# A change to a kernel

A Trainium2 kernel in raw Bass. Each change is traced through the code before it is run; then its result is given, and at the end why.

## The inputs

From the reference program:

~~~python
kernel_name = 'mk_vit_tower_postln_d1_tok_img1024_r4_6b3ebd'
~~~

The reference program's inputs, by name, type and shape:

~~~text
x: float32 [16, 3, 96, 96]
L0_tok_W_lin: float32 [256, 768]
L0_tok_b_lin: float32 [256]
L0_tok_class_token: float32 [1, 1, 256]
L0_tok_position_embeddings: float32 [1, 37, 256]
L0_attn_Wq: float32 [256, 1024]
L0_attn_Wk: float32 [256, 1024]
L0_attn_Wv: float32 [256, 512]
L0_attn_Wa: float32 [256, 8]
L0_attn_Wb: float32 [256, 8]
L0_attn_Wg: float32 [256, 512]
L0_attn_Wo: float32 [512, 256]
L0_attn_A_log: float32 [8]
L0_attn_dt_bias: float32 [8]
L0_attn_conv_q: float32 [1024, 4]
L0_attn_conv_k: float32 [1024, 4]
L0_attn_conv_v: float32 [512, 4]
L0_attn_o_norm_w: float32 [64]
L0_ffn_weight_q: int8 [256, 256]
L0_ffn_weight_scale: float32 [256]
L0_ffn_bias: float32 [256]
~~~

## The kernel

This version passes the check below. Parts that the changes do not touch are left out, as marked.

~~~python
from contextlib import ExitStack
import numpy as np
import concourse.bass as bass
from concourse import mybir
F32 = mybir.dt.float32
BF16 = mybir.dt.bfloat16
I8 = mybir.dt.int8
I32 = mybir.dt.int32
ALU = mybir.AluOpType
ACT = mybir.ActivationFunctionType
AX = mybir.AxisListType
P = 128
NSEQ, T = 16, 37
NCP = NSEQ // 2
SEAT = 64
NTOK = NSEQ * T
HSEQ = NSEQ // 2
HTOK = HSEQ * T
D = 256
DC = D // P
NF = 6
NPATCH = T - 1
HPATCH = HSEQ * NPATCH
H, KD, VD = 8, 128, 64
NPAIR = H // 2
NCH = 2 * H
KS = 4
ROWS = SEAT + T
XW = 2 * T
BETA_ROW = 32
EPS_NORM2 = 1e-12
EPS_RMS = 1e-5
EPS_LN = 1e-5
EPS_Q = 1e-6
EULER = float(np.e)
MAGIC = 12582912.0
WARM = 8
CUTS = (0, 8, 18, 28, T)
FIRST_STEP = T - 1
OUT_ROWS = ((28, T), (18, 28), (8, 18), (0, 8))
NOUT = len(OUT_ROWS)
PIECES = ((0, 512), (512, NTOK))
FIRST_PIECES = ((0, HTOK), (HTOK, 512), (512, NTOK))
N_FIRST = 13 + NOUT
N_ZEROED = N_FIRST + 3
NT = 5
TAIL = NTOK - (NT - 1) * P
GROUPS = ((0, 1), (2, 3), (4,))
NG = len(GROUPS)
LN_STEPS = tuple(2 * len(g) + 1 for g in GROUPS)
Q_STEPS = tuple(len(g) + 2 for g in GROUPS)
def rows_of(n):
    return P if n < NT - 1 else TAIL
def group_of(n):
    return n // 2
def vit_layer(nc, xT, wlin, wq, wk, wv, wg, wab, wo, pos, vecs, taps, adt, onw, idn, wffn, fvec, out):
    with ExitStack() as ctx:
        def sb(name, shape, dt=F32):
            return ctx.enter_context(nc.sbuf_tensor(name, shape, dt))
        def bank2(name):
            return ctx.enter_context(nc.psum_tensor(name, [P, 2, 512], F32))
        def sem(name):
            return ctx.enter_context(nc.semaphore(name))
        def scratch(name, shape):
            return nc.dram_tensor(name, shape, F32, kind="Internal").ap()
        z_rows = scratch("z_rows", (BETA_ROW + H, NTOK))
        e_rows = scratch("e_rows", (H, P, NCP * XW))
        w_rows = [scratch(f"w_rows{j}", (P, hi - lo, T)) for j, (lo, hi) in enumerate(OUT_ROWS)]
        x_sb = sb("x_sb", [P, 2, NF, HPATCH])
        wlin_sb = sb("wlin_sb", [P, NF, D])
        ident = sb("ident", [P, P])
        pos_sb = sb("pos_sb", [P, DC, T])
        vec_sb = sb("vec_sb", [P, 2, DC])
        tap_sb = sb("tap_sb", [P, NPAIR * 5 * KS])
        wab_sb = sb("wab_sb", [P, DC, BETA_ROW + H])
        adt_sb = sb("adt_sb", [P, 2])
        onw_sb = sb("onw_sb", [P, 1])
        wkq_sb = sb("wkq_sb", [P, 2, NPAIR, DC, 2 * KD])
        wv_sb = sb("wv_sb", [P, NPAIR, DC, 2 * VD])
        wg_sb = sb("wg_sb", [P, NPAIR, DC, 2 * VD])
        wo_sb = sb("wo_sb", [P, NPAIR, D])
        wf8 = sb("wf8", [P, DC * D // 4], I32)
        wf = sb("wf", [P, DC, D], BF16)
        fv_sb = sb("fv_sb", [P, 2, D])
        idb16 = sb("idb16", [P, P], BF16)
        hT = sb("hT", [P, DC, NTOK])
        clsp = sb("clsp", [P, DC])
        posb = sb("posb", [P, DC, NPATCH])
        conv = [sb(f"conv{j}", [P, NTOK]) for j in range(3)]
        KQ = sb("KQ", [P, H, NSEQ, 2, T])
        squares = sb("squares", [P, H, NTOK])
        qsq = [squares[:, j, :] for j in range(H)]
        e_sb = [sb(f"e_sb{j}", [P, NCP * XW]) for j in range(3)]
        z_sb = sb("z_sb", [BETA_ROW + H, NTOK])
        za, zb, zabs, ztanh, btanh, zpos, alpha_pos, alpha_neg, alpha_row, beta = [
            sb(n, [P, T]) for n in ("za", "zb", "zabs", "ztanh", "btanh", "zpos", "alpha_pos", "alpha_neg", "alpha_row", "beta")]
        expA = sb("expA", [P, 1])
        euler = sb("euler", [P, 1])
        silu_warm = sb("silu_warm", [P, 1])
        diag = sb("diag", [P, T * T])
        dec = sb("dec", [P, T * T])
        X = sb("X", [P, T, 2, T])
        n2c, rk2, cs, nk, rn = [sb(n, [P, T]) for n in ("n2c", "rk2", "cs", "nk", "rn")]
        tmp = sb("tmp", [P, 19 * 18])
        Ls = sb("Ls", [P, T, T])
        half_c = sb("half_c", [P, 1])
        Wout = [sb(f"Wout{j}", [P, hi - lo, T]) for j, (lo, hi) in enumerate(OUT_ROWS)]
        Wt = sb("Wt", [ROWS, NCP, H, T])
        xv = sb("xv", [P, NTOK])
        v_conv = [conv[(NCH + p) % 3] for p in range(3)] + [sb("v_conv3", [P, NTOK])]
        vT = [sb(f"vT{j}", [P, NSEQ * SEAT]) for j in range(2)]
        Vt = wkq_sb[:, :, :, :, :].rearrange("p a b c d -> p (a b c d)").rearrange("p (q n c) -> p q n c", q=NPAIR, c=P)
        ones = sb("ones", [P, VD])
        blk = sb("blk", [P, P])
        nqe = x_sb[:, :, :, :].rearrange("p a f n -> p (a f n)")[:, 0:NPAIR * NTOK].rearrange("p (q t) -> p q t", t=NTOK)
        gateT = sb("gateT", [P, NPAIR, NTOK])
        norm_tiles = squares[:, NPAIR:2 * NPAIR, :].rearrange("p q (x t) -> p (q x) t", x=2)
        osq = [norm_tiles[:, j, :] for j in range(2)]
        rs_o = [norm_tiles[:, 2 + j, :] for j in range(6)]
        OT = squares[:, 0:NPAIR, :]
        mq_bias = sb("mq_bias", [P, 1])
        q_bias = sb("q_bias", [P, 1])
        mhalf_c = sb("mhalf_c", [P, 4])
        kq_flat = KQ[:, :, :, :, :].rearrange("p h n x t -> p (h n x t)")
        def tiles_in(j):
            return kq_flat[:, j * NT * D:(j + 1) * NT * D].rearrange("p (n d) -> p n d", d=D)
        h1, h1b, hr, f2, x2, res = [tiles_in(j) for j in range(6)]
        alpha = wlin_sb[:, :, :].rearrange("p j d -> p (j d)")[:, 0:T * T].rearrange("p (s t) -> p s t", t=T)
        wlin_flat = wlin_sb[:, :, :].rearrange("p j d -> p (j d)").bitcast(BF16)
        hq = wlin_flat[:, 0:NT * D].rearrange("p (n d) -> p n d", d=D)
        hqT = wlin_flat[:, NT * D:2 * NT * D].rearrange("p (n c t) -> p n c t", c=DC, t=P)
        st1 = sb("st1", [P, NT, 6])
        mv1 = sb("mv1", [P, NT, 2])
        rs1 = sb("rs1", [P, NT])
        amax = sb("amax", [P, NT])
        qs = sb("qs", [P, NT])
        rqs = sb("rqs", [P, NT])
        st2 = sb("st2", [P, NT, 6])
        mv2 = sb("mv2", [P, NT, 2])
        ve = sb("ve", [P, 2, NT])
        rs2 = sb("rs2", [P, NT])
        nm1 = sb("nm1", [P, NT])
        nmr = sb("nmr", [P, NT])
        warm = sb("warm", [P, 512], BF16)
        PB = [bank2(f"PB{j}") for j in range(3)]
        SC = bank2("SC")
        def flat(j):
            return PB[j][:, :, :].rearrange("p a b -> p (a b)")[:, 0:NTOK]
        BANK = [PB[j][:, x, :] for j in range(3) for x in range(2)] + [SC[:, 0, :]]
        PX = [BANK[max(n - 1, 0)][0:rows_of(n), (n == 1) * D:(n == 1) * D + D] for n in range(NT)]
        PF = PX
        PO = BANK[4:7]
        PSS = SC[:, 1, 0:HTOK]
        PQT = [PO[group_of(n)].bitcast(BF16)[:, (n % 2) * DC * P:(n % 2 + 1) * DC * P].rearrange("p (c t) -> p c t", c=DC)[:, :, 0:rows_of(n)]
               for n in range(NT)]
        small_loaded = sem("small_loaded")
        patch_loaded = [sem(f"patch_loaded{j}") for j in range(NF)]
        late_patch_loaded = [sem(f"late_patch_loaded{j}") for j in range(NF)]
        wk_loaded = [sem(f"wk_loaded{p}") for p in range(NPAIR)]
        wq_loaded = [sem(f"wq_loaded{p}") for p in range(NPAIR)]
        ident_loaded = sem("ident_loaded")
        wv_loaded = sem("wv_loaded")
        wg_loaded = sem("wg_loaded")
        tail_loaded = sem("tail_loaded")
        zeroed = sem("zeroed")
        warm_zeroed = sem("warm_zeroed")
        patch_done = sem("patch_done")
        h_step = sem("h_step")
        z_done = sem("z_done")
        z_copied = sem("z_copied")
        z_stored = sem("z_stored")
        z_loaded = sem("z_loaded")
        alpha_zeroed = sem("alpha_zeroed")
        adt_exp = sem("adt_exp")
        z_step = sem("z_step")
        zpos_made = sem("zpos_made")
        zabs_made = sem("zabs_made")
        alpha_act = sem("alpha_act")
        alpha_pool = sem("alpha_pool")
        beta_dve = sem("beta_dve")
        decay_scanned = sem("decay_scanned")
        proj_done = sem("proj_done")
        conv0_made = sem("conv0_made")
        tapped = sem("tapped")
        silu_done = sem("silu_done")
        scores_done = sem("scores_done")
        e_copied = sem("e_copied")
        e_stored = [sem(f"e_stored{x}") for x in range(2)]
        x_loaded = sem("x_loaded")
        qsq_made = sem("qsq_made")
        solve_pre = sem("solve_pre")
        decayed = sem("decayed")
        solve_step = sem("solve_step")
        nk_made = sem("nk_made")
        rn_made = sem("rn_made")
        wout_made = [sem(f"wout_made{j}") for j in range(NOUT)]
        w_stored = [sem(f"w_stored{j}") for j in range(NOUT)]
        w_last = sem("w_last")
        w_early = sem("w_early")
        unit_done = sem("unit_done")
        unit_taken = sem("unit_taken")
        v_tapped = sem("v_tapped")
        xv_copied = sem("xv_copied")
        l_scaled = sem("l_scaled")
        v_silu = sem("v_silu")
        vtrans_done = sem("vtrans_done")
        v_copied = sem("v_copied")
        o_done = sem("o_done")
        osq_made = sem("osq_made")
        ss_done = sem("ss_done")
        ssn_made = sem("ssn_made")
        rsl_made = sem("rsl_made")
        rs_made = sem("rs_made")
        og_made = sem("og_made")
        ot_made = sem("ot_made")
        wo_ready = sem("wo_ready")
        ffn_weights_made = sem("ffn_weights_made")
        x1_done = sem("x1_done")
        ln1_step = [sem(f"ln1_step{g}") for g in range(NG)]
        rs1_made = sem("rs1_made")
        nm1_made = sem("nm1_made")
        h1_made = sem("h1_made")
        h1b_made = sem("h1b_made")
        q_step = [sem(f"q_step{g}") for g in range(NG)]
        hr_made = sem("hr_made")
        hq_made = sem("hq_made")
        qT_done = sem("qT_done")
        hqT_made = sem("hqT_made")
        ffn_done = sem("ffn_done")
        scaled_made = sem("scaled_made")
        x2_made = [sem(f"x2_made{g}") for g in range(NG)]
        ln2_step = [sem(f"ln2_step{g}") for g in range(NG)]
        rs2_made = sem("rs2_made")
        nmr_made = sem("nmr_made")
        res_made = sem("res_made")
        late_res_made = sem("late_res_made")
        alpha_spread = sem("alpha_spread")
        stored = sem("stored")
        def by_parity(x):
            return x.rearrange("p (n s t) -> p s n t", s=2, t=T)
        W_READS = 16 * 2 * (NOUT - 1)
        block = ctx.enter_context(nc.Block())
        def steps_before(s):
            return 2 * (FIRST_STEP - s)
        def x_read(q, h, par):
            return q.dma_start(X[par * SEAT + h:par * SEAT + SEAT:H, :, :, :].rearrange("p s x t -> p s (x t)"),
                               e_rows[h][par * SEAT:par * SEAT + T, :].rearrange("s (n c) -> n s c", c=XW))
        def w_read(q, j, par):
            lo, hi = OUT_ROWS[j]
            return q.dma_start(Wt[par * SEAT + lo:par * SEAT + hi, :, :, :].rearrange("s n h t -> s (n h) t"),
                               w_rows[j][par * SEAT:(par + 1) * SEAT, :, :].rearrange("p s t -> s p t"))
        @block.sync
        def _(sp):
            for j in range(NF):
                sp.dma_start(x_sb[:, 0, j, :], xT[0, j]).then_inc(patch_loaded[j], 16)
                sp.dma_start(wlin_sb[:, j, :], wlin[j]).then_inc(patch_loaded[j], 16)
            for j in range(NF):
                sp.dma_start(x_sb[:, 1, j, :], xT[1, j]).then_inc(late_patch_loaded[j], 16)
            for p in range(NPAIR):
                sp.dma_start(wkq_sb[:, 0, p, :, :], wk[p]).then_inc(wk_loaded[p], 16)
                sp.dma_start(wkq_sb[:, 1, p, :, :], wq[p]).then_inc(wq_loaded[p], 16)
            sp.dma_start(ident[:, :], idn).then_inc(ident_loaded, 16)
            sp.dma_start(wv_sb[:, :, :, :], wv).then_inc(wv_loaded, 16)
            sp.wait_ge(z_copied, 1)
            sp.dma_start(z_rows, z_sb[:, :]).then_inc(z_stored, 16)
            sp.wait_ge(z_stored, 16)
            for par in range(2):
                p = slice(par * SEAT, (par + 1) * SEAT)
                for row, z in ((0, za), (BETA_ROW, zb)):
                    sp.dma_start(z[p, :], z_rows[row:row + H, :].rearrange("h (n x t) -> x n h t", x=2, t=T)[par]).then_inc(z_loaded, 16)
            sp.dma_start(wg_sb[:, :, :, :], wg).then_inc(wg_loaded, 16)
            sp.dma_start(wo_sb[:, :, :], wo).then_inc(tail_loaded, 16)
            sp.dma_start(wf8[:, :], wffn).then_inc(tail_loaded, 16)
            sp.dma_start(fv_sb[:, :, :], fvec.unsqueeze(0).broadcast_to([P, 2, D])).then_inc(tail_loaded, 16)
            sp.dma_start(onw_sb[:, :], onw).then_inc(tail_loaded, 16)
            for h in range(H + 1):
                if h < H:
                    sp.wait_ge(e_copied, h + 1)
                    sp.dma_start(e_rows[h], e_sb[h % 3][:, :]).then_inc(e_stored[h % 2], 16)
                if h > 0:
                    sp.wait_ge(e_stored[(h - 1) % 2], 16 * ((h - 1) // 2 + 1))
                    for par in range(2):
                        x_read(sp, h - 1, par).then_inc(x_loaded, 16)
            for j in range(NOUT):
                sp.wait_ge(wout_made[j], 1)
                sp.dma_start(w_rows[j], Wout[j][:, :, :]).then_inc(w_stored[j], 16)
                sp.wait_ge(w_stored[j], 16)
                if j < NOUT - 1:
                    for par in range(2):
                        w_read(sp, j, par).then_inc(w_early, 16)
                else:
                    w_read(sp, j, 0).then_inc(w_last, 16)
            sp.wait_ge(res_made, 2)
            sp.dma_start(out[0:2 * P, :].rearrange("(n p) d -> p n d", p=P), res[:, 0:2, :]).then_inc(stored, 16)
            sp.wait_ge(late_res_made, 2)
            sp.dma_start(out[2 * P:4 * P, :].rearrange("(n p) d -> p n d", p=P), res[:, 2:4, :]).then_inc(stored, 16)
            sp.wait_ge(late_res_made, 3)
            sp.dma_start(out[4 * P:NTOK, :], res[0:TAIL, 4, :]).then_inc(stored, 16)
            sp.wait_ge(stored, 16 * 3)
        @block.gpsimd
        def _(gp):
            gp.memset(diag[:, :], 0.0).then_inc(zeroed, 1)
            for j in range(2):
                gp.memset(vT[j][:, :].rearrange("p (n s) -> p n s", s=SEAT)[:, :, T:], 0.0).then_inc(zeroed, 1)
            gp.memset(ones[:, :], 1.0).then_inc(zeroed, 1)
            gp.memset(blk[:, :], 0.0).then_inc(zeroed, 1)
            for j in range(NOUT):
                gp.memset(Wout[j][:, :, :], 0.0).then_inc(zeroed, 1)
            gp.memset(mq_bias[:, :], -EPS_NORM2 * EPS_RMS).then_inc(zeroed, 1)
            gp.memset(q_bias[:, :], EPS_NORM2 * EPS_RMS).then_inc(zeroed, 1)
            gp.memset(mhalf_c[:, :], -0.5).then_inc(zeroed, 1)
            gp.memset(half_c[:, :], 0.5).then_inc(zeroed, 1)
            gp.memset(euler[:, :], EULER).then_inc(zeroed, 1)
            gp.memset(mv1[:, :, :], 0.0).then_inc(zeroed, 1)
            gp.memset(mv2[:, :, :], 0.0).then_inc(zeroed, 1)
            gp.memset(amax[:, :], 1.0).then_inc(zeroed, 1)
            gp.wait_ge(zeroed, N_FIRST)
            gp.memset(diag[:, 0:T * T:T + 1], 1.0).then_inc(zeroed, 1)
            for h in range(2):
                gp.wait_ge(zeroed, N_FIRST + 1 + h)
                gp.memset(blk[h * VD:(h + 1) * VD, h * VD:(h + 1) * VD], 1.0 / VD).then_inc(zeroed, 1)
            def square_q(h):
                gp.wait_ge(silu_done, 2 * h + 2)
                q = KQ[:, h, :, 1, :]
                gp.tensor_tensor(qsq[h].rearrange("p (n t) -> p n t", t=T), q, q, ALU.mult).then_inc(qsq_made, 1)
            def decays():
                gp.wait_ge(small_loaded, 16 * 5)
                gp.tensor_tensor(expA[:, :], euler[:, :], adt_sb[:, 0:1], ALU.pow).then_inc(adt_exp, 1)
                gp.wait_ge(alpha_act, 2)
                gp.tensor_scalar(ztanh[:, :], ztanh[:, :], 0.5, 0.5, ALU.mult, ALU.add).then_inc(alpha_pool, 1)
                gp.wait_ge(alpha_pool, 1)
                gp.wait_ge(adt_exp, 1)
                gp.tensor_tensor(alpha_neg[:, :], ztanh[:, :], expA[:, :].broadcast_to([P, T]), ALU.pow).then_inc(alpha_pool, 1)
                gp.wait_ge(zpos_made, 1)
                gp.tensor_tensor(alpha_pos[:, :], euler[:, :].broadcast_to([P, T]), zpos[:, :], ALU.pow).then_inc(alpha_pool, 1)
                gp.wait_ge(alpha_pool, 3)
                gp.tensor_tensor(alpha_row[:, :], alpha_neg[:, :], alpha_pos[:, :], ALU.mult).then_inc(alpha_pool, 1)
            def row_norm():
                gp.wait_ge(solve_pre, 3)
                gp.tensor_tensor(nk[:, :], n2c[:, :], half_c[:, :].broadcast_to([P, T]), ALU.pow).then_inc(nk_made, 1)
                gp.wait_ge(nk_made, 1)
                gp.tensor_tensor(rn[:, :], cs[:, :], nk[:, :], ALU.mult).then_inc(rn_made, 1)
            def row_out(j):
                lo, hi = OUT_ROWS[j]
                t0 = max(c for c in CUTS if c <= lo)
                gp.wait_ge(rn_made, 1)
                gp.wait_ge(zeroed, N_ZEROED)
                gp.wait_ge(solve_step, steps_before(lo))
                gp.tensor_tensor(Wout[j][:, :, t0:], X[:, lo:hi, 1, t0:], rn[:, lo:hi].unsqueeze(2).broadcast_to([P, hi - lo, T - t0]),
                                 ALU.mult).then_inc(wout_made[j], 1)
            gp.wait_ge(zeroed, N_ZEROED)
            gp.wait_ge(patch_done, 2 * DC)
            gp.memset(alpha[:, :, 0:1], 0.0).then_inc(alpha_zeroed, 1)
            decays()
            for h in range(H):
                square_q(h)
            row_norm()
            for j in range(NOUT - 1):
                row_out(j)
            gp.wait_ge(tail_loaded, 16 * 4)
            def deviation(g, norm):
                step, rs, made = ((ln1_step, rs1, rs1_made), (ln2_step, rs2, rs2_made))[norm]
                t = slice(GROUPS[g][0], GROUPS[g][-1] + 1)
                gp.wait_ge(step[g], LN_STEPS[g])
                gp.tensor_tensor(rs[:, t], ve[:, norm, t], mhalf_c[:, 0:len(GROUPS[g])], ALU.pow).then_inc(made, 1)
            def with_bias(n):
                gp.wait_ge(h1_made, n + 1)
                r = rows_of(n)
                gp.tensor_tensor(h1b[0:r, n, :], h1[0:r, n, :], fv_sb[0:r, 1, :], ALU.add).then_inc(h1b_made, 1)
            def residual(n):
                gp.wait_ge(scaled_made, n + 1)
                gp.wait_ge(h1b_made, n + 1)
                gp.tensor_tensor(x2[:, n, :], f2[:, n, :], h1b[:, n, :], ALU.add).then_inc(x2_made[0], 1)
            deviation(0, 0)
            with_bias(0)
            with_bias(1)
            deviation(1, 0)
            deviation(2, 0)
            residual(0)
            residual(1)
            with_bias(2)
            with_bias(3)
            deviation(0, 1)
            with_bias(4)
            deviation(1, 1)
            deviation(2, 1)
        @block.scalar
        def _(act):
            act.dma_start(pos_sb[:, :, :], pos).then_inc(small_loaded, 16)
            act.dma_start(vec_sb[:, :, :], vecs).then_inc(small_loaded, 16)
            act.dma_start(wab_sb[:, :, :], wab).then_inc(small_loaded, 16)
            act.dma_start(tap_sb[:, :], taps).then_inc(small_loaded, 16)
            act.dma_start(adt_sb[:, :], adt).then_inc(small_loaded, 16)
            def bank_of(c):
                return flat((c + 2) % 3)
            def tap0(c):
                act.wait_ge(proj_done, c + 1)
                if c > 2:
                    act.wait_ge(silu_done, c - 2)
                i = ((c // 4) * 5 + c % 4) * KS + KS - 1
                act.activation(conv[c % 3][:, :], bank_of(c), ACT.Copy,
                               scale=tap_sb[:, i:i + 1]).then_inc(conv0_made, 1)
            def silu(c):
                act.wait_ge(tapped, 3 * c + 3)
                act.activation(KQ[:, c // 2, :, c % 2, :], conv[c % 3][:, :].rearrange("p (n t) -> p n t", t=T), ACT.Silu).then_inc(silu_done, 1)
            def copy_e(h):
                act.wait_ge(scores_done, h + 1)
                if h > 2:
                    act.wait_ge(e_stored[(h - 3) % 2], 16 * ((h - 3) // 2 + 1))
                act.activation(e_sb[h % 3][:, :].rearrange("p (b c) -> p b c", b=2), SC[:, :, 0:NCP * XW // 2], ACT.Copy).then_inc(e_copied, 1)
            def unit_bank(u):
                return flat(u % 3)
            def tap0_v(p):
                act.wait_ge(unit_done, p + 1)
                if p < 3:
                    act.wait_ge(silu_done, NCH - 2 + p)
                i = (p * 5 + 4) * KS + KS - 1
                act.activation(v_conv[p][:, :], unit_bank(p), ACT.Copy, scale=tap_sb[:, i:i + 1]).then_inc(conv0_made, 1)
            def silu_v(p):
                act.wait_ge(v_tapped, 3 * p + 3)
                if p > 1:
                    act.wait_ge(vtrans_done, p - 1)
                act.activation(vT[p % 2][:, :].rearrange("p (n s) -> p n s", s=SEAT)[:, :, 0:T],
                               v_conv[p][:, :].rearrange("p (n t) -> p n t", t=T), ACT.Silu).then_inc(v_silu, 1)
            def copy_v3():
                act.wait_ge(unit_done, 4)
                act.activation(xv[:, :], unit_bank(3), ACT.Copy).then_inc(xv_copied, 1)
            def scaled_l(first, last):
                for s in range(first, last - 1, -1):
                    if s == FIRST_STEP:
                        act.wait_ge(solve_pre, 3)
                    if s + 1 in CUTS[1:]:
                        act.wait_ge(decayed, len(CUTS) - CUTS.index(s + 1))
                    act.activation(Ls[:, s, 0:s], X[:, 0:s, 0, s], ACT.Copy, scale=cs[:, s:s + 1]).then_inc(l_scaled, 1)
            def copy_vt(p):
                act.wait_ge(vtrans_done, p + 1)
                act.activation(Vt[0:ROWS, p, :, :].rearrange("p (b n) c -> p b (n c)", b=2), SC[0:ROWS, :, :], ACT.Copy).then_inc(v_copied, 1)
            def gate(p, u):
                act.wait_ge(unit_done, u + 1)
                act.activation(gateT[:, p, :], unit_bank(u), ACT.Silu).then_inc(unit_taken, 1)
            def q_floor(p, u):
                act.wait_ge(unit_done, u + 1)
                act.activation(nqe[:, p, :], unit_bank(u), ACT.Relu, bias=mq_bias[:, 0:1],
                               scale=EPS_RMS).then_inc(unit_taken, 1)
            act.wait_ge(small_loaded, 16 * 5)
            act.activation(silu_warm[:, :], adt_sb[:, 0:1], ACT.Silu)
            tap0(0)
            act.wait_ge(z_done, 1)
            act.activation(z_sb[:, :].rearrange("p (a n) -> p a n", a=2), SC[0:BETA_ROW + H, :, 0:HTOK], ACT.Copy).then_inc(z_copied, 1)
            tap0(1)
            silu(0)
            tap0(2)
            silu(1)
            tap0(3)
            silu(2)
            tap0(4)
            act.wait_ge(z_loaded, 16 * 4)
            act.activation(zabs[:, :], za[:, :], ACT.Abs, bias=adt_sb[:, 1:2]).then_inc(zabs_made, 1)
            act.activation(btanh[:, :], zb[:, :], ACT.Tanh, scale=0.5).then_inc(alpha_act, 1)
            act.wait_ge(zabs_made, 1)
            act.activation(ztanh[:, :], zabs[:, :], ACT.Tanh, scale=0.5).then_inc(alpha_act, 1)
            silu(3)
            copy_e(0)
            tap0(5)
            silu(4)
            tap0(6)
            silu(5)
            copy_e(1)
            tap0(7)
            silu(6)
            tap0(8)
            silu(7)
            copy_e(2)
            tap0(9)
            silu(8)
            tap0(10)
            act.wait_ge(alpha_pool, 4)
            act.wait_ge(alpha_zeroed, 1)
            act.activation(alpha[:, :, 1:], alpha_row[:, 1:].unsqueeze(1).broadcast_to([P, T, T - 1]), ACT.Copy).then_inc(alpha_spread, 1)
            silu(9)
            copy_e(3)
            tap0(11)
            silu(10)
            tap0(12)
            silu(11)
            copy_e(4)
            tap0(13)
            silu(12)
            tap0(14)
            silu(13)
            copy_e(5)
            tap0(15)
            silu(14)
            tap0_v(0)
            copy_e(6)
            silu(15)
            tap0_v(1)
            copy_e(7)
            tap0_v(2)
            tap0_v(3)
            copy_v3()
            silu_v(0)
            silu_v(1)
            copy_vt(0)
            silu_v(2)
            copy_vt(1)
            scaled_l(FIRST_STEP, 22)
            copy_vt(2)
            scaled_l(21, 1)
            for p in range(NPAIR):
                gate(p, 4 + p)
            for p in range(NPAIR):
                q_floor(p, 8 + p)
            def square_o(i):
                act.wait_ge(o_done, i + 1)
                if i > 1:
                    act.wait_ge(ss_done, i - 1)
                for s in range(2):
                    act.activation(by_parity(osq[i % 2])[:, s], PO[(2 * i + s) % 3][:, 0:HTOK // 2].rearrange("p (n t) -> p n t", t=T),
                                   ACT.Square).then_inc(osq_made, 1)
            def log_ss(i):
                act.wait_ge(ssn_made, i + 1)
                act.activation(rs_o[i % 6], rs_o[i % 6], ACT.Ln, bias=q_bias[:, 0:1]).then_inc(rsl_made, 1)
            def inverse_root(i):
                act.wait_ge(rsl_made, i + 1)
                act.activation(rs_o[i % 6], rs_o[i % 6], ACT.Exp, scale=-0.5).then_inc(rs_made, 1)
            def norm1(n):
                act.wait_ge(nm1_made, group_of(n) + 1)
                r = rows_of(n)
                act.activation(h1[0:r, n, :], PX[n], ACT.Identity, bias=nm1[0:r, n:n + 1],
                               scale=rs1[0:r, n:n + 1]).then_inc(h1_made, 1)
            def rounded(n):
                g, r = group_of(n), rows_of(n)
                act.wait_ge(q_step[g], Q_STEPS[g])
                act.activation(hr[0:r, n, :], h1[0:r, n, :], ACT.Copy, bias=MAGIC, scale=rqs[0:r, n:n + 1]).then_inc(hr_made, 1)
            def integers(n):
                r = rows_of(n)
                act.wait_ge(hr_made, n + 1)
                act.activation(hq[0:r, n, :], hr[0:r, n, :], ACT.Copy, bias=-MAGIC).then_inc(hq_made, 1)
            def norm2(n):
                act.wait_ge(nmr_made, 1)
                act.activation(res[:, n, :], x2[:, n, :], ACT.Identity, bias=nmr[:, n:n + 1],
                               scale=rs2[:, n:n + 1]).then_inc(res_made, 1)
            silu_v(3)
            act.wait_ge(w_stored[NOUT - 1], 16)
            w_read(act, NOUT - 1, 1).then_inc(w_last, 16)
            copy_vt(3)
            act.activation(silu_warm[:, :], expA[:, :], ACT.Ln)
            square_o(0)
            square_o(1)
            log_ss(0)
            square_o(2)
            log_ss(1)
            square_o(3)
            log_ss(2)
            square_o(4)
            log_ss(3)
            square_o(5)
            log_ss(4)
            square_o(6)
            log_ss(5)
            inverse_root(0)
            inverse_root(1)
            square_o(7)
            for i in range(2, 6):
                inverse_root(i)
            log_ss(6)
            log_ss(7)
            inverse_root(6)
            inverse_root(7)
            norm1(0)
            norm1(1)
            rounded(0)
            rounded(1)
            integers(0)
            integers(1)
            norm1(2)
            norm1(3)
            norm1(4)
            rounded(2)
            rounded(3)
            integers(2)
            integers(3)
            rounded(4)
            integers(4)
            norm2(0)
            norm2(1)
        @block.vector
        def _(dve):
            dve.memset(warm[:, :], 0.0).then_inc(warm_zeroed, 1)
            dve.wait_ge(small_loaded, 16 * 5)
            for m in range(DC):
                dve.tensor_scalar(posb[:, m, :], pos_sb[:, m, 1:T], vec_sb[:, 0, m:m + 1], None, ALU.add).then_inc(h_step, 1)
            dve.tensor_tensor(clsp[:, :], vec_sb[:, 1, :], pos_sb[:, :, 0], ALU.add).then_inc(h_step, 1)
            dve.wait_ge(h_step, 3)
            hv = hT[:, :, :].rearrange("p c (n t) -> p c n t", t=T)
            for m in range(DC):
                dve.tensor_copy(hv[:, m, :, 0], clsp[:, m:m + 1].broadcast_to([P, NSEQ])).then_inc(h_step, 1)
            for half in range(2):
                for m in range(DC):
                    dve.wait_ge(patch_done, half * DC + m + 1)
                    src = PB[m][:, half, 0:HPATCH].rearrange("p (n t) -> p n t", t=NPATCH)
                    dve.tensor_tensor(hv[:, m, half * HSEQ:(half + 1) * HSEQ, 1:T], src,
                                      posb[:, m:m + 1, :].broadcast_to([P, HSEQ, NPATCH]),
                                      ALU.add).then_inc(h_step, 1)
            def conv_taps(c):
                y = conv[c % 3][:, :].rearrange("p (n t) -> p n t", t=T)
                x = flat((c + 2) % 3).rearrange("p (n t) -> p n t", t=T)
                for d in range(1, KS):
                    if d == 1:
                        dve.wait_ge(conv0_made, c + 1)
                    else:
                        dve.wait_ge(tapped, 3 * c + d - 1)
                    i = ((c // 4) * 5 + c % 4) * KS + KS - 1 - d
                    dve.scalar_tensor_tensor(y[:, :, d:], x[:, :, 0:T - d], tap_sb[:, i:i + 1], y[:, :, d:],
                                             ALU.mult, ALU.add).then_inc(tapped, 1)
# ... lines 617 to 653 left out
            def out_weights():
                dve.wait_ge(tail_loaded, 16 * 4)
                dve.tensor_scalar(wo_sb[:, :, :], wo_sb[:, :, :], onw_sb[:, 0:1], None, ALU.mult).then_inc(wo_ready, 1)
            def ffn_weights():
                dve.tensor_copy(wf[:, :, :].rearrange("p c n -> p (c n)"), wf8[:, :].bitcast(I8)).then_inc(ffn_weights_made, 1)
                dve.wait_ge(ident_loaded, 16)
                dve.tensor_copy(idb16[:, :], ident[:, :]).then_inc(ffn_weights_made, 1)
# ... lines 661 to 663 left out
            ffn_weights()
            dve.wait_ge(x_loaded, 16 * 2 * H)
            x_flat = X[:, :, :, :].rearrange("p s x t -> p (s x t)")
            dve.tensor_scalar(n2c[:, :], x_flat[:, 0:T * XW:XW + 1], EPS_NORM2, None, ALU.max).then_inc(solve_pre, 1)
# ... lines 668 to 673 left out
            def decay(b):
                lo, hi = CUTS[b], CUTS[b + 1]
                part = X[:, 0:hi, :, lo:hi]
                dve.tensor_tensor(part, part, dec[:, :].rearrange("p (s t) -> p s t", t=T)[:, 0:hi, lo:hi]
                                  .unsqueeze(2).broadcast_to([P, hi, 2, hi - lo]), ALU.mult).then_inc(decayed, 1)
            for b in range(len(CUTS) - 2, -1, -1):
                decay(b)
            def solve(s):
                rows = T - s
                if s + 1 in CUTS[1:]:
                    dve.wait_ge(decayed, len(CUTS) - CUTS.index(s + 1))
                if s < FIRST_STEP:
                    dve.wait_ge(solve_step, steps_before(s))
                dve.wait_ge(l_scaled, FIRST_STEP - s + 1)
                part = tmp[:, 0:s * rows].rearrange("p (s t) -> p s t", t=rows)
                dve.tensor_tensor(part, X[:, s:s + 1, 1, s:T].broadcast_to([P, s, rows]),
                                  Ls[:, s, 0:s].unsqueeze(2).broadcast_to([P, s, rows]), ALU.mult).then_inc(solve_step, 1)
                dve.wait_ge(solve_step, steps_before(s) + 1)
                dve.tensor_tensor(X[:, 0:s, 1, s:T], X[:, 0:s, 1, s:T], part, ALU.subtract).then_inc(solve_step, 1)
# ... lines 693 to 700 left out
            def gated(i):
                p, half = i % NPAIR, i // NPAIR
                t = slice(half * HTOK, (half + 1) * HTOK)
                dve.wait_ge(unit_taken, p + 1)
                for s in range(2):
                    dve.wait_ge(osq_made, 2 * i + s + 1)
                    dve.tensor_tensor(by_parity(OT[:, p, t])[:, s], PO[(2 * i + s) % 3][:, 0:HTOK // 2].rearrange("p (n t) -> p n t", t=T),
                                      by_parity(gateT[:, p, t])[:, s], ALU.mult).then_inc(og_made, 1)
            def with_floor(i):
                p, half = i % NPAIR, i // NPAIR
                t = slice(half * HTOK, (half + 1) * HTOK)
                dve.wait_ge(ss_done, i + 1)
                dve.wait_ge(unit_taken, NPAIR + p + 1)
                if i > 5:
                    dve.wait_ge(ot_made, i - 5)
                dve.tensor_tensor(rs_o[i % 6], PSS, nqe[:, p, t], ALU.add).then_inc(ssn_made, 1)
            def normed(i):
                p, half = i % NPAIR, i // NPAIR
                t = slice(half * HTOK, (half + 1) * HTOK)
                dve.wait_ge(rs_made, i + 1)
                dve.wait_ge(og_made, 2 * i + 2)
                dve.tensor_tensor(OT[:, p, t], OT[:, p, t], rs_o[i % 6], ALU.mult).then_inc(ot_made, 1)
            def moments(g, norm, step):
                st, mv = ((st1, mv1), (st2, mv2))[norm]
                k = len(GROUPS[g])
                t = slice(GROUPS[g][0], GROUPS[g][-1] + 1)
                for i, n in enumerate(GROUPS[g]):
                    r = rows_of(n)
                    dve.wait_ge(step[g], i + 1)
                    dve.bn_aggr(mv[0:r, n, :], st[0:r, n, :]).then_inc(step[g], 1)
                dve.wait_ge(step[g], 2 * k)
                dve.tensor_scalar(ve[:, norm, t], mv[:, t, 1], EPS_LN, None, ALU.add).then_inc(step[g], 1)
            def bank_full(n):
                return max(n + 1, 2)
            def stats(g):
                for n in GROUPS[g]:
                    r = rows_of(n)
                    dve.wait_ge(x1_done, bank_full(n))
                    dve.bn_stats(st1[0:r, n, :], PX[n]).then_inc(ln1_step[g], 1)
                moments(g, 0, ln1_step)
            def centre(g, mv, rs, nm, made, done):
                t = slice(GROUPS[g][0], GROUPS[g][-1] + 1)
                dve.wait_ge(made, g + 1)
                dve.scalar_tensor_tensor(nm[:, t], mv[:, t, 0], -1.0, rs[:, t], ALU.mult, ALU.mult).then_inc(done, 1)
            def q_scale(g):
                t = slice(GROUPS[g][0], GROUPS[g][-1] + 1)
                for n in GROUPS[g]:
                    r = rows_of(n)
                    dve.wait_ge(h1_made, n + 1)
                    dve.tensor_reduce(amax[0:r, n:n + 1], h1[0:r, n, :], AX.X, ALU.max, apply_absolute_value=True).then_inc(q_step[g], 1)
                dve.wait_ge(q_step[g], len(GROUPS[g]))
                dve.tensor_scalar(qs[:, t], amax[:, t], EPS_Q, 1.0 / 127.0, ALU.max, ALU.mult).then_inc(q_step[g], 1)
                dve.wait_ge(q_step[g], len(GROUPS[g]) + 1)
                dve.reciprocal(rqs[:, t], qs[:, t]).then_inc(q_step[g], 1)
            def clip(g):
                for n in GROUPS[g]:
                    dve.wait_ge(qT_done, GROUPS[g][-1] + 1)
                    dve.tensor_scalar(hqT[:, n, :, 0:rows_of(n)], PQT[n], -128.0, 127.0, ALU.max, ALU.min).then_inc(hqT_made, 1)
            def scaled(g):
                for n in GROUPS[g]:
                    r = rows_of(n)
                    dve.wait_ge(ffn_done, bank_full(n))
                    dve.scalar_tensor_tensor(f2[0:r, n, :], PF[n], qs[0:r, n:n + 1], fv_sb[0:r, 0, :],
                                             ALU.mult, ALU.mult).then_inc(scaled_made, 1)
            def residuals(g):
                for n in GROUPS[g]:
                    r = rows_of(n)
                    dve.wait_ge(scaled_made, n + 1)
                    dve.wait_ge(h1b_made, n + 1)
                    dve.tensor_tensor(x2[0:r, n, :], f2[0:r, n, :], h1b[0:r, n, :], ALU.add).then_inc(x2_made[g], 1)
            def stats2(g):
                for i, n in enumerate(GROUPS[g]):
                    r = rows_of(n)
                    dve.wait_ge(x2_made[g], i + 1)
                    dve.bn_stats(st2[0:r, n, :], x2[0:r, n, :]).then_inc(ln2_step[g], 1)
                moments(g, 1, ln2_step)
            def late_norm2(g):
                dve.wait_ge(rs2_made, g + 1)
                for n in GROUPS[g]:
                    r = rows_of(n)
                    dve.tensor_scalar(res[0:r, n, :], x2[0:r, n, :], mv2[0:r, n, 0:1], rs2[0:r, n:n + 1],
                                      ALU.subtract, ALU.mult).then_inc(late_res_made, 1)
# ... lines 783 to 829 left out
        def _(pe):
# ... lines 831 to 844 left out
            def project(c):
                p, h, x = c // 4, c // 2 % 2, c % 2
                pe.wait_ge((wk_loaded, wq_loaded)[x][p], 16)
                if c > 2:
                    pe.wait_ge(tapped, 3 * (c - 2))
                for lo, hi in FIRST_PIECES if c == 0 else PIECES:
                    if c == 0:
                        pe.wait_ge(h_step, 7 if hi == HTOK else 9)
                    for k in range(DC):
                        mm = pe.matmul(flat((c + 2) % 3)[:, lo:hi], wkq_sb[:, x, p, k, h * KD:(h + 1) * KD],
                                       hT[:, k, lo:hi], start=(k == 0), stop=(k == DC - 1))
                mm.then_inc(proj_done, 1)
            def scores(h):
                pe.wait_ge(silu_done, 2 * h + 2)
                if h == 0:
                    pe.wait_ge(z_copied, 1)
                else:
                    pe.wait_ge(e_copied, h)
                for n in range(NCP):
                    for s in range(2):
                        mm = pe.matmul(SC[s * SEAT:s * SEAT + T, n // 4, (n % 4) * XW:(n % 4 + 1) * XW], KQ[:, h, 2 * n + s, 0, :],
                                       KQ[:, h, 2 * n + s, :, :].rearrange("p x t -> p (x t)"), start=True, stop=True)
                mm.then_inc(scores_done, 1)
            def alpha_beta():
                for half in range(2):
                    for k in range(DC):
                        mm = pe.matmul(SC[0:BETA_ROW + H, half, 0:HTOK], wab_sb[:, k, :],
                                       hT[:, k, half * HTOK:(half + 1) * HTOK], start=(k == 0), stop=(k == DC - 1))
                mm.then_inc(z_done, 1)
            def unit_free(u):
                if u < 3:
                    pe.wait_ge(tapped, 3 * (NCH - 2 + u))
                elif u < 6:
                    pe.wait_ge(v_tapped, 3 * (u - 2))
                elif u == 6:
                    pe.wait_ge(xv_copied, 1)
                    pe.wait_ge(conv0_made, NCH + 4)
                else:
                    pe.wait_ge(unit_taken, u - 6)
            def from_h(u, p, wt):
                unit_free(u)
                for lo, hi in PIECES:
                    for k in range(DC):
                        mm = pe.matmul(flat(u % 3)[:, lo:hi], wt[:, p, k, :], hT[:, k, lo:hi], start=(k == 0), stop=(k == DC - 1))
                mm.then_inc(unit_done, 1)
            def q_norms(u, p):
                pe.wait_ge(qsq_made, 2 * p + 2)
                unit_free(u)
                for lo, hi in PIECES:
                    for h in range(2):
                        mm = pe.matmul(flat(u % 3)[h * VD:(h + 1) * VD, lo:hi], ones[:, :], qsq[2 * p + h][:, lo:hi], start=True, stop=True)
                mm.then_inc(unit_done, 1)
            def v_trans(p):
                pe.wait_ge(v_silu, p + 1)
                if p == 0:
                    pe.wait_ge(e_copied, H)
                else:
                    pe.wait_ge(v_copied, p)
                for n in range(NCP):
                    mm = pe.transpose(SC[0:ROWS, n // 4, (n % 4) * P:(n % 4 + 1) * P], vT[p % 2][:, n * P:n * P + ROWS], ident[:, :])
                mm.then_inc(vtrans_done, 1)
# ... lines 906 to 950 left out
            def keep_busy(count):
                for _ in range(count):
                    pe.matmul(PO[0], warm[:, 0:P], warm[:, :], start=True, stop=True)
# ... lines 954 to 968 left out
            def square_sums(i):
                pe.wait_ge(osq_made, 2 * i + 2)
                if i > 0:
                    pe.wait_ge(ssn_made, i)
                else:
                    pe.wait_ge(v_copied, NPAIR)
                pe.matmul(PSS, blk[:, :], osq[i % 2], start=True, stop=True).then_inc(ss_done, 1)
            def out_project(i, tiles):
                p = i % NPAIR
                pe.wait_ge(wo_ready, 1)
                pe.wait_ge(ot_made, i + 1)
                for n in tiles:
                    t = slice(n * P, n * P + rows_of(n))
                    last = p == NPAIR - 1
                    mm = pe.matmul(PX[n], OT[:, p, t], wo_sb[:, p, :], start=False, stop=(last and n != 0))
                    if last:
                        mm.then_inc(x1_done, 1)
            def q_trans(n):
                r = rows_of(n)
                pe.wait_ge(hq_made, n + 1)
                for c in range(DC):
                    mm = pe.transpose(PQT[n][:, c, :], hq[0:r, n, c * P:(c + 1) * P], idb16[0:r, 0:r])
                mm.then_inc(qT_done, 1)
            def ffn(n):
                pe.wait_ge(hqT_made, n + 1)
                for c in range(DC):
                    mm = pe.matmul(PF[n], hqT[:, n, c, 0:rows_of(n)], wf[:, c, :], start=(c == 0), stop=(c == DC - 1))
                mm.then_inc(ffn_done, 1)
# ... lines 997 to 1038 left out
def by_pair(w, width):
    return w.reshape(DC, P, NPAIR, width).transpose(2, 1, 0, 3)
def kernel(**inputs):
# ... lines 1042 to 1056 left out
    adt = np.tile(np.stack([g("attn_A_log"), g("attn_dt_bias")], 1), (NSEQ, 1))
# ... lines 1058 to 1072 left out
    args = [nc.dram_tensor(k, v.shape, mybir.dt.from_np(v.dtype), kind="ExternalInput").ap() for k, v in arrays.items()]
    out = nc.dram_tensor("out_rows", (NTOK, D), F32, kind="ExternalOutput").ap()
# ... lines 1075 to 1078 left out
~~~

## The check

Each version is built for the chip and then run in the instruction-level simulator with its race detector on. The run must end, and the outputs must be finite and agree with the reference within bounds. A version can fail by a data race, a semaphore race, a deadlock, NaN or inf, wrong values, a read of memory that it has not written, or a refusal by the build. The simulator fills memory that was never written with NaN and refuses most reads of bytes that still belong to an earlier tile. The race detector takes semaphore waits and drains, with what follows from them, as order. Queue order serves between TensorE's matmuls and transposes, except in the row-tile case below; on another engine it does not order a compute instruction's write after an earlier compute instruction's read, whatever the distance. It also counts as data races, when nothing orders them, two engines on one PSUM bank and 32-partition quadrant, reads included; two matmuls from different row tiles of one tiling mode into one bank and quadrant; and two Pool instructions in which different Q7 cores both read or both write the same 16 partitions, the cores being counted from each operand's start partition. A wait on an engine's compute instruction covers its earlier compute instructions. Most reads of SBUF or PSUM bytes last written under another tensor's name are refused, padding included.

## Change 1, to the kernel above

~~~diff
--- before.py
+++ after.py
@@ -185,7 +185,7 @@
         silu_done = sem("silu_done")
         scores_done = sem("scores_done")
         e_copied = sem("e_copied")
-        e_stored = [sem(f"e_stored{x}") for x in range(2)]
+        e_stored = [sem(f"e_stored{h}") for h in range(H)]
         x_loaded = sem("x_loaded")
         qsq_made = sem("qsq_made")
         solve_pre = sem("solve_pre")
@@ -273,14 +273,10 @@
             sp.dma_start(wf8[:, :], wffn).then_inc(tail_loaded, 16)
             sp.dma_start(fv_sb[:, :, :], fvec.unsqueeze(0).broadcast_to([P, 2, D])).then_inc(tail_loaded, 16)
             sp.dma_start(onw_sb[:, :], onw).then_inc(tail_loaded, 16)
-            for h in range(H + 1):
-                if h < H:
-                    sp.wait_ge(e_copied, h + 1)
-                    sp.dma_start(e_rows[h], e_sb[h % 3][:, :]).then_inc(e_stored[h % 2], 16)
-                if h > 0:
-                    sp.wait_ge(e_stored[(h - 1) % 2], 16 * ((h - 1) // 2 + 1))
-                    for par in range(2):
-                        x_read(sp, h - 1, par).then_inc(x_loaded, 16)
+            for h in range(H):
+                sp.wait_ge(e_stored[h], 16)
+                for par in range(2):
+                    x_read(sp, h, par).then_inc(x_loaded, 16)
             for j in range(NOUT):
                 sp.wait_ge(wout_made[j], 1)
                 sp.dma_start(w_rows[j], Wout[j][:, :, :]).then_inc(w_stored[j], 16)
@@ -406,8 +402,10 @@
             def copy_e(h):
                 act.wait_ge(scores_done, h + 1)
                 if h > 2:
-                    act.wait_ge(e_stored[(h - 3) % 2], 16 * ((h - 3) // 2 + 1))
+                    act.wait_ge(e_stored[h - 3], 16)
                 act.activation(e_sb[h % 3][:, :].rearrange("p (b c) -> p b c", b=2), SC[:, :, 0:NCP * XW // 2], ACT.Copy).then_inc(e_copied, 1)
+                act.wait_ge(e_copied, h + 1)
+                act.dma_start(e_rows[h], e_sb[h % 3][:, :]).then_inc(e_stored[h], 16)
             def unit_bank(u):
                 return flat(u % 3)
             def tap0_v(p):
~~~

### Trace

**Step 1. The hunks.**
- Hunk 1: `e_stored` grows from two semaphores to eight (`e_stored0`..`e_stored7`).
- Hunk 2: on SP, the `e_copied` waits and the stores to `e_rows[h]` go. What stays is `sp.wait_ge(e_stored[h], 16)` and two `x_read` calls per head, each adding 16 to `x_loaded`.
- Hunk 3: in `copy_e(h)` on ACT, the reuse wait becomes `act.wait_ge(e_stored[h - 3], 16)`. After the copy come `act.wait_ge(e_copied, h + 1)` and the store `act.dma_start(e_rows[h], e_sb[h % 3][:, :])`. Buffers touched: `e_sb[0..2]`, `e_rows[0..7]`, and `X` through the reads.

**Step 2. Semaphore count.** Do six more fit? Counting the list: loads 25; through `h_step` 29; `z_loaded` 33; `decay_scanned` 42; `e_copied` 48; old `e_stored` 50; `rn_made` 57; `w_early` 67; `x1_done` 86; the rest to `stored` 114. The new total is 120. The Trainium skill's overview gives 256 per NeuronCore. Even with some of the 256 on the core reserved, there is room. The f-string names `e_stored{h}` are distinct.

**Step 3. The store reads what the copy wrote.** ACT runs `act.activation(e_sb[h % 3]..., ACT.Copy).then_inc(e_copied, 1)`, and the DMA on its own queue then reads `e_sb[h % 3]`. Would queue order alone be relied on? No: `act.wait_ge(e_copied, h + 1)` stands between them.
- h=0: copy to `e_sb[0]`, `e_copied` becomes 1, the wait for 1 passes, the store is issued.
- h=4: copy to `e_sb[1]`, count 5, wait 5.
- h=7: `e_sb[1]`, count 8, wait 8.

The printed code increments `e_copied` only in `copy_e`, once per head in order 0..7, so count h+1 can be met only by copy h. The increment sits on the activation, so it fires on completion. The write-to-read order holds.

**Step 4. Buffer reuse.** Three buffers serve eight heads. Which store must end before copy h writes? The one that read `e_sb[(h - 3) % 3]`.
- h=0,1,2: first use, no wait needed.
- h=3: writes `e_sb[0]`, waits `e_stored[0]` for 16; store 0 read `e_sb[0]`.
- h=5: writes `e_sb[2]`, waits `e_stored[2]`.
- h=7: writes `e_sb[1]`, waits `e_stored[4]`, whose store read `e_sb[1]`.

Each semaphore gets exactly one DMA of 16, so 16 means the whole transfer is done. The DMA page warns that two DMAs in flight sharing a semaphore can fill each other's count; with one semaphore per head that cannot occur. The write-after-read is closed by the `e_stored[h - 3]` wait.

**Step 5. DRAM store, then read on another queue.** `x_read(sp, h, par)` reads `e_rows[h]`, which ACT's queue now writes. Nothing orders the two queues by themselves. The line `sp.wait_ge(e_stored[h], 16)` precedes both reads of head h, for h=0, 3 and 7 alike. `e_rows[h]` is a separate region per head, written whole as 128 by 592 and matching `e_sb`'s `NCP * XW` = 8 * 74 = 592. The reads take partitions 0..36 and 64..100 within it. Covered.

**Step 6. `x_loaded`.** Eight heads times two reads times 16 gives 256. DVE waits `16 * 2 * H` = 256. Several reads may be in flight on one semaphore, but the printed wait asks only for the full total, which no subset reaches. The destination rows `par*SEAT + h` step 8 end at 64·par+63, giving 8 rows per read, disjoint across h and par. No write-write overlap in `X`.

**Step 7. Removed SP waits.** `sp.wait_ge(e_copied, h + 1)` is gone. What rested on it? The store itself, which moved, and SP's later knowledge that copies were done. The latter follows still: `e_stored[h]` reaches 16 only after a store issued behind ACT's `e_copied` wait. The later SP work waits on its own semaphores: `wout_made[j]`, `w_stored[j]`, `res_made`, `late_res_made`. SP's final `stored` count is untouched.

The old wait in ACT also learned what SP had passed before the store, such as `z_stored` and the earlier `e_stored` waits. Does any printed ACT access lean on that? `za` and `zb` are read after `act.wait_ge(z_loaded, 16 * 4)`. `scaled_l` reads `X` after `solve_pre` 3, which DVE posts after `x_loaded` 256. `nqe`, over `x_sb`, and `Vt`, over `wkq_sb`, are written after PE's `unit_done` and `vtrans_done`; PE itself waited `wk_loaded` and `wq_loaded` before projecting, and the patch matmuls precede `patch_done`. `z_sb` is written once by ACT, before its store. None of these needs the lost path.

**Step 8. Deadlock.** Could ACT block itself or a peer? The new wait on `e_copied` follows ACT's own copy, so it resolves once that copy ends. `copy_e(3)` waits store 0, which ACT issued three calls earlier in its own order and which depends on nobody else. `copy_e(h)` starts after `scores_done` h+1; PE's `scores(h)` needs `silu_done` 2h+2 and `e_copied` h. For h=0: `silu(0)` and `silu(1)` precede `copy_e(0)` on ACT. For h=3: `silu(6)` and `silu(7)` lie before `copy_e(2)`, earlier still. For h=7: `silu(15)` precedes `copy_e(7)`. SP now waits only on ACT's stores, in rising h, and ACT waits nothing from the `x_read` calls until `solve_pre`, which comes after `copy_e(7)`. The removed dependence of ACT on SP's progress loosens the old chain. The left-out kernel lines could in principle mention `e_stored`; they are not guessed at.

**Step 9. Operand legality and the neighbours.** May ACT issue this store? It is a plain fp32 SBUF-to-DRAM copy with no cast, accumulate or transpose; the DMA page allows plain transfers from SP or ACT. The source is SBUF, not `SC`, so the PSUM rule against DMA is not met. The pattern is 128 partitions outermost with 592 contiguous elements, far below 65,535 descriptors per engine. The neighbours: after `copy_e(6)` comes `silu(15)`, after `copy_e(7)` `tap0_v(2)`; neither writes `e_sb` nor waits on a store. `copy_e`'s read of `SC` is unaltered; PE's next write to `SC` waits `e_copied` h or, in `v_trans(0)`, `e_copied` H. The same bytes of `SC` are read as before, so no new uninitialised read arises there.

**Step 10. Weighing.** No fault emerges. The riskiest new access is ACT's DMA read of `e_sb[h % 3]` right behind the activation that writes it; `act.wait_ge(e_copied, h + 1)` closes it. Its counterpart, the cross-queue DRAM read, is closed by `sp.wait_ge(e_stored[h], 16)`. The remaining doubt lies in unseen lines that may use `e_stored`. The forecast is that the version passes with the same values.

Verdict before the run: it passes the check (chance of passing: 95 in 100).

### Result

The version passed the check. It also gave the right result on a Trainium2 chip.

## Why change 1 passed

A near version failed with a semaphore race:

~~~text
SemaphoreRace: Activation (I-309) increments semaphore 148:e_stored0 from 16 to 32 and is not ordered after SP (I-93)'s wait for it >= 16, which can be met by Activation (I-281) (incremented it to 16) and also by this update: on hardware the wait may pass after either.
~~~

From that version to this one:

~~~diff
--- before.py
+++ after.py
@@ -186,5 +186,5 @@
         scores_done = sem("scores_done")
         e_copied = sem("e_copied")
-        e_stored = [sem(f"e_stored{x}") for x in range(2)]
+        e_stored = [sem(f"e_stored{h}") for h in range(H)]
         x_loaded = sem("x_loaded")
         qsq_made = sem("qsq_made")
@@ -275,5 +275,5 @@
             sp.dma_start(onw_sb[:, :], onw).then_inc(tail_loaded, 16)
             for h in range(H):
-                sp.wait_ge(e_stored[h % 2], 16 * (h // 2 + 1))
+                sp.wait_ge(e_stored[h], 16)
                 for par in range(2):
                     x_read(sp, h, par).then_inc(x_loaded, 16)
@@ -403,8 +403,8 @@
                 act.wait_ge(scores_done, h + 1)
                 if h > 2:
-                    act.wait_ge(e_stored[(h - 3) % 2], 16 * ((h - 3) // 2 + 1))
+                    act.wait_ge(e_stored[h - 3], 16)
                 act.activation(e_sb[h % 3][:, :].rearrange("p (b c) -> p b c", b=2), SC[:, :, 0:NCP * XW // 2], ACT.Copy).then_inc(e_copied, 1)
                 act.wait_ge(e_copied, h + 1)
-                act.dma_start(e_rows[h], e_sb[h % 3][:, :]).then_inc(e_stored[h % 2], 16)
+                act.dma_start(e_rows[h], e_sb[h % 3][:, :]).then_inc(e_stored[h], 16)
             def unit_bank(u):
                 return flat(u % 3)
~~~

The easiest place to break was the completion count, since stores from ACT's queue can now overlap. Store 0 and store 2 are issued with no wait on any store between them, because `copy_e` waits for an earlier store only under `if h > 2`.

The near version put both on `e_stored[h % 2]`. The message shows it: Activation (I-309) raises `e_stored0` from 16 to 32 while nothing orders it after SP (I-93)'s wait for 16, which I-281 was meant to meet; by the code nothing orders it after I-281's increment either. By the code I-281 is likely store 0 and I-309 store 2. SP could then read `e_rows[0]` on increments belonging partly to store 2. The DMA page states the rule: two DMAs in flight on one semaphore can fill each other's count, so each in-flight slot needs its own.

Here `.then_inc(e_stored[h], 16)` gives each semaphore one DMA, so `sp.wait_ge(e_stored[h], 16)` and `act.wait_ge(e_stored[h - 3], 16)` each have one possible source. `act.wait_ge(e_copied, h + 1)` keeps the store behind the copy.

In the kernel before the change two shared semaphores were safe because SP issued the stores itself: its wait for `e_stored[0]` at 16 stood before it issued store 2.

The trace in hindsight. The forecast was right. Step 4 decided it: "Each semaphore gets exactly one DMA of 16", with the shared-semaphore hazard taken from the DMA page; step 5 applied the same wait to the DRAM reads. Recounted: 114 semaphores become 120, `x_loaded` reaches 8 * 2 * 16 = 256, and a row is 8 * 74 = 592 elements.

Step 10 ranked the read of `e_sb[h % 3]` behind its copy as the riskiest access; the near run broke instead at the count of steps 4 and 5. Step 8 left open unseen lines that might mention `e_stored`, and step 7 relied on patch matmuls not printed; the pass and the right result on the chip settle both doubts for this version.

To carry over. When DMAs move from the queue that waits on their semaphore to another engine's queue, check whether two on one semaphore can now be in flight before the waiter has passed the first count. If so, and a wait asks for less than the full total, each in-flight DMA needs its own semaphore, or the second must be issued after a wait for the first.
